# A change to a kernel

A Trainium2 kernel in raw Bass. Each change is traced through the code before it is run; then its result is given, and at the end why.

## The inputs

From the reference program:

~~~python
kernel_name = 'mk_recurrent_d2_jaxref_r8_0e49ab'
~~~

The reference program's inputs, by name, type and shape:

~~~text
L0_attn_x: float32 [4, 1024, 128]
L0_attn_w_attn: float32 [384, 128]
L0_attn_w_proj: float32 [128, 128]
L0_ffn_weight: float32 [128, 128]
L0_ffn_alpha: float32 [1]
L0_ffn_bias: float32 [128]
L1_attn_W_in: float32 [384, 128]
L1_attn_W_out: float32 [128, 128]
L1_ffn_router_w: float32 [8, 128]
L1_ffn_router_b: float32 [8]
L1_ffn_w1: float32 [8, 512, 128]
L1_ffn_b1: float32 [8, 512]
L1_ffn_w2: float32 [8, 128, 512]
L1_ffn_b2: float32 [8, 128]
L1_ffn_ln_w: float32 [128]
L1_ffn_ln_b: float32 [128]
~~~

## The kernel

This version passes the check below. Parts that the changes do not touch are left out, as marked.

~~~python
from contextlib import ExitStack
import concourse.bass as bass
import numpy as np
from concourse import mybir
F32 = mybir.dt.float32
F16 = mybir.dt.float16
BF16 = mybir.dt.bfloat16
ALU = mybir.AluOpType
ACT = mybir.ActivationFunctionType
AX = mybir.AxisListType
P = 128
B, T, C = 4, 1024, 128
NT = B * T // P
TAUS = T // P
H, D = 16, 8
W = 64
NG = 4
NPAIR = H // 2
VW = 32
EPS0 = 1e-5
IL = 4
NEG = -1e30
ORD = 5
SW = C + H
E, FF = 8, 512
FB = FF // P
CHEB1, CHEB2 = 7, 8
_ALPHA = np.arange(1, ORD + 2, dtype=np.float32) ** -1.5
_BETA = np.cumsum(_ALPHA[::-1])[::-1][1:].astype(np.float32)
BETA = [float(v) for v in _BETA / _BETA.sum()]
INV = float(D) ** -0.5
CLIP = 1.0 - 1e-6
R1, R2, R3, R4, R5 = (b ** 0.5 for b in BETA)
C3, C4, C5 = 4 * R3 / R1, 8 * R4, 16 * R5 / R1
SQUARED = (C3 ** 0.5) / R1
PARTS = [(0, 0), (1, 0), (0, 1)]
SLOT = 512
BLK = SLOT // P
PASSES = (2 * B * T - E) // SLOT + E
LEAD = 8
GATE = 5
assert LEAD + PASSES < NT
TCOLS = E * E + E + PASSES
class Tile:
    def __init__(self, t, m):
        self.static = isinstance(t, int)
        if self.static:
            t, m = (4 * t + m) // 4, (4 * t + m) % 4
        self.t, self.m = t, m
        self.batch = m % 4
        self.tau = t + m // 4
        self.index = t * 4 + m
        self.exists = not self.static or 0 <= self.index < NT
        self.first = self.static and self.tau == 0
    def before(self, lag):
        return Tile(self.t, self.m - lag)
    def count(self, per, k):
        return self.t * (4 * per) + (self.m * per + k)
class Stage:
    def __init__(self, sem, per=1):
        self.sem, self.per = sem, per
    def wait(self, engine, tile, k=None):
        if tile.static and tile.index < 0:
            return
        k = self.per if k is None else k
        if tile.static and tile.index >= NT:
            tile, k = Tile(TAUS - 1, 3), self.per
        engine.wait_ge(self.sem, tile.count(self.per, k))
def pipeline(engine, step, lags):
    for n in range(8):
        step(Tile(0, n))
    with engine.Fori(2, TAUS) as t:
        for k in range(4):
            step(Tile(t, k))
    for n in range(lags):
        step(Tile(TAUS, n))
def keys_steps(c):
    return CHEB1 * c - min(c, B)
def after(engine, sem, value):
    if value > 0:
        engine.wait_ge(sem, value)
def turn(engine, sem):
    engine.sem_inc(sem, 1)
def program(nc, x, proj_w, ffn_w, alpha, bias0, out_w, rope, eye, win_max, win_exp, pair_sel,
            router_w, router_b, cheb_w, cheb_out_w, tri, descend, earlier, slot_tab, experts_w, b1, b2, ln_w, ln_b, out):
    ctx = ExitStack()
    with ctx:
        def sb(name, shape, dt=F32):
            return ctx.enter_context(nc.sbuf_tensor(name, shape, dt))
        def bank(name, shape, dt=F32):
            return ctx.enter_context(nc.psum_tensor(name, shape, dt))
        def sem(name):
            return ctx.enter_context(nc.semaphore(name))
        def stage(name, per=1):
            return Stage(sem(name), per)
        x_all = sb("x_all", [P, NT, C])
        xn1_all = sb("xn1_all", [P, NT, C])
# ... lines 98 to 111 left out
        half_sb = sb("half_sb", [P, 1])
        early = sb("early", [P, 24 * P])
        early1 = sb("early1", [P, 5 * ORD * SW])
        kt = early1[:, 13 * P:25 * P].bitcast(F16).rearrange("p (b g t) -> p b g t", b=4, g=NG)
        xn, xnt, xn1, xn1t = (early[:, 4 * P * i:4 * P * i + 4 * P].rearrange("p (b c) -> p b c", b=4) for i in range(4))
        pair_sb = early[:, 16 * P:20 * P].bitcast(BF16).rearrange("p (i c) -> p i c", i=NPAIR)
        mm_sb = early[:, 20 * P:24 * P].bitcast(BF16).rearrange("p (b c) -> p b c", b=4)
        wp = early1[:, 0:4 * C]
        wraw, wneg = early1[:, 4 * C:5 * C], early1[:, 5 * C:6 * C]
# ... lines 121 to 157 left out
        rn = sb("rn", [P, 3, E])
        owner_f = sb("owner_f", [1, PASSES, E])
        owner = sb("owner", [1, PASSES], mybir.dt.int32)
        slots = sb("slots", [P, 2, NT], mybir.dt.int32)
        x16 = sb("x16", [P, NT, 2 * C], F16)
# ... lines 163 to 171 left out
        shift = sb("shift", [P, 3])
        kv = sb("kv", [P, 2, ORD * SW])
        pr = sb("pr", [P, ORD, SW])
        nd, oc, oct_ = yts[:, 0:SW], yn, ynt
        dn = sb("dn", [P, 2, H])
        stats2 = sb("stats2", [P, B, 6])
        mv2 = sb("mv2", [P, 2, B, 2])
        rstd2 = sb("rstd2", [P, 2, 2, B])
        eps2_sb = sb("eps2_sb", [P, B])
        m_ps = [bank(f"m_ps{i}", [P, NG, P]) for i in range(2)]
        e_ps = [bank(f"e_ps{i}", [P, 2, 2 * P]) for i in range(2)]
        p_ps = bank("p_ps", [P, 4 * C])
        q_ps = bank("q_ps", [P, 2 * NG, P], F16)
        t_ps = bank("t_ps", [P, 4, P])
        y_ps = bank("y_ps", [P, 4, P])
        tb_ps = t_ps[:, :, :].rearrange("p a b -> p (a b)").bitcast(BF16)
        carry = early[0:1, 0:B * ORD * SW].rearrange("p (b w) -> p b w", b=B)
        last_sb = early[:, 0:2 * ORD * SW].rearrange("p (b w) -> p b w", b=2)
        y2, e2, res0, acc0 = (xs[:, i, :, :, :].rearrange("p h s d -> p (h s d)").bitcast(F32).rearrange("p (b c) -> p b c", b=B)
                              for i in range(4))
        cheb = early1[:, :].rearrange("p (m j w) -> p j m w", m=5, j=ORD)
        xin, xg16 = (xs[:, 2 * i:2 * i + 2, :, :, :].rearrange("p b h s d -> p (b h s d)") for i in range(2))
        xin = xin.rearrange("p (i k c) -> p i k c", i=2, k=BLK)
        xg16 = xg16.rearrange("p (i s t) -> p i s t", i=2, s=2)
        ysb = rt[:, 0:4, :, :].rearrange("p k n e -> p (k n e)").rearrange("p (i k c) -> p i k c", i=2, k=BLK)
        s1_all = xn1t_all
        hid = [pexp[:, :, :, :].rearrange("p j a b -> p (j a b)"),
               vd[:, :, :, :, :].rearrange("p a b i w -> p (a b i w)")[:, 0:FB * B * P]]
        hid = [a.bitcast(F16).rearrange("p (s f t) -> p s f t", s=2, f=FB) for a in hid]
        gel = [rot[:, i, :, :].rearrange("p a b -> p (a b)") for i in range(2)] + \
              [qt[:, 2 * i:2 * i + 2, :, :].rearrange("p b g t -> p (b g t)").bitcast(F32) for i in range(2)]
        w16 = experts_sb[:, :, :].bitcast(F16).rearrange("p k (s c) -> p k s c", s=2)
        res1, acc1 = (gel[i].rearrange("p (b c) -> p b c", b=B) for i in range(2))
# ... lines 205 to 207 left out
        d_ps = [e_ps[i][:, :, :].rearrange("p a (h b) -> p (a h) b", b=P) for i in range(2)]
        cc_ps = [y_ps[:, :, :].rearrange("p a b -> p (a b)"), q_ps[:, :, :].rearrange("p a b -> p (a b)").bitcast(F32)]
        o_ps = p_ps[:, 3 * C:4 * C]
        xt_ps = t_ps[:, :, :].rearrange("p a b -> p (a b)").bitcast(F16)
        pos_ps = d_ps[0].rearrange("p b c -> p (b c)")
        xbuf = nc.dram_tensor("xbuf", (PASSES * SLOT, 2 * C), F16, kind="Internal").ap()
        ybuf = nc.dram_tensor("ybuf", (PASSES * SLOT, C), F32, kind="Internal").ap()
        s_carry = [sem(f"s_carry{b}") for b in range(B)]
        s_out = [sem(f"s_out{i}") for i in range(2)]
        s_late_weights = sem("s_late_weights")
# ... lines 218 to 291 left out
        s_y_copied = sem("s_y_copied")
        s_carry_copied = sem("s_carry_copied")
        s_oc_copied = sem("s_oc_copied")
        s_s1_copied = sem("s_s1_copied")
        s_cw_copied = sem("s_cw_copied")
        s_tanh = sem("s_tanh")
        s_keys = sem("s_keys")
        s_outs = sem("s_outs")
        s_biased = sem("s_biased")
# ... lines 301 to 309 left out
        def _(sp):
            xv = x.rearrange("b (t p) c -> p t b c", p=P)
            xo = x_all[:, :, :].rearrange("p (t b) c -> p t b c", b=B)
            weights = [(wp[:, 0:3 * C], proj_w), (wraw[:, :], ffn_w), (alpha_sb[:, :], alpha), (bias0_sb[:, :], bias0),
                       (wo[:, :], out_w), (rope_sb[:, :, :], rope), (eye_sb[:, :], eye), (rw[:, :], router_w),
                       (rb[:, :], router_b)]
            sp.dma_start(xo[:, 0, :, :], xv[:, 0, :, :]).then_inc(s_x[0], 16)
            for dst, src in weights:
                sp.dma_start(dst, src).then_inc(s_weights, 16)
            sp.dma_start(xo[:, 1, :, :], xv[:, 1, :, :]).then_inc(s_x[1], 16)
            for t in range(2, TAUS):
                sp.dma_start(xo[:, t, :, :], xv[:, t, :, :]).then_inc(s_x[2], 16)
            for dst, src in [(w_in[:, :], cheb_w), (w_out[:, :], cheb_out_w), (tri_sb[:, :], tri), (desc_sb[:, :], descend), (tab_sb[:, :], slot_tab),
                             (b1_sb[:, :, :], b1), (b2_sb[:, :], b2),
                             (lnw_sb[:, :], ln_w), (lnb_sb[:, :], ln_b)]:
                sp.dma_start(dst, src).then_inc(s_late_weights, 16)
            for e in range(E):
                k = slice(2 * FB * e, 2 * FB * e + 2 * FB)
                sp.dma_start(experts_sb[:, k, :], experts_w[:, k, :]).then_inc(s_experts, 16)
            sp.wait_ge(s_cleared, 1)
            for i in range(PASSES):
                sp.dma_start(xbuf[SLOT * i:SLOT * i + SLOT, :].rearrange("(k p) c -> p k c", p=P), zero_sb[:, :].unsqueeze(1).to_broadcast([P, BLK, 2 * C])).then_inc(s_zeroed, 16)
            def load_up(i):
                after(sp, s_gelu, 2 * FB * (i - 1))
                expert = sp.value_load(owner[0:1, i:i + 1], min_val=0, max_val=E - 1)
                sp.dma_start(wb1[:, i % 2, :, :, :], w16[:, bass.ds(expert * (2 * FB), FB), :, :]).then_inc(s_up_in[i % 2], 16)
                sp.dma_start(b1b[:, i % 2, :].unsqueeze(1), b1_sb[:, bass.ds(expert, 1), :]).then_inc(s_up_in[i % 2], 16)
            def load_down(i):
                after(sp, s_pass_done, i - 1)
                expert = sp.value_load(owner[0:1, i:i + 1], min_val=0, max_val=E - 1)
                sp.dma_start(wb2[:, i % 2, :, :, :], w16[:, bass.ds(expert * (2 * FB) + FB, FB), :, :]).then_inc(s_down_in[i % 2], 16)
            def load_rows(i):
                after(sp, s_rows_transposed, i - 1)
                sp.dma_start(xin[:, i % 2, :, :], xbuf[SLOT * i:SLOT * i + SLOT, :].rearrange("(k p) c -> p k c", p=P)).then_inc(s_rows_in[i % 2], 16)
            def carry_row(c):
                sp.wait_ge(s_carry_copied, c + 1)
                sp.dma_start(carry[0:1, c % B, :], last_sb[P - 1:P, c % 2, :]).then_inc(s_carry[c % B], 16)
            def store(i):
                sp.wait_ge(s_y_copied, i + 1)
                sp.dma_start(ybuf[SLOT * i:SLOT * i + SLOT, :].rearrange("(k p) c -> p k c", p=P), ysb[:, i % 2, :, :]).then_inc(s_rows_out[i % 2], 16)
            for c in range(LEAD - 1):
                carry_row(c)
            weights_split.wait(sp, Tile(TAUS - 1, 3))
            sp.wait_ge(s_owner, 1)
            for i in range(2):
                load_up(i)
                load_down(i)
            sp.wait_ge(s_scattered, 16 * 2 * NT)
            load_rows(0)
            load_rows(1)
            for c in range(LEAD - 1, NT):
                i = c - LEAD
                if -1 <= i < PASSES - 3:
                    load_rows(i + 3)
                if 0 <= i < PASSES - 2:
                    load_up(i + 2)
                if 0 < i <= PASSES:
                    store(i - 1)
                if c < NT - B:
                    carry_row(c)
                if 0 <= i < PASSES - 2:
                    load_down(i + 2)
            for n in range(TAUS):
                sp.wait_ge(s_result, n + 1)
                sp.dma_start(out.rearrange("b (t p) c -> p t b c", p=P)[:, n, :, :], res[n % 2]).then_inc(s_out[n % 2], 16)
            sp.wait_ge(s_out[0], 16 * TAUS // 2)
            sp.wait_ge(s_out[1], 16 * TAUS // 2)
        @block.gpsimd
        def _(pool):
            pool.dma_start(eye16_sb[:, :], eye).then_inc(s_masks, 16)
            pool.dma_start(eyeb_sb[:, :], eye).then_inc(s_masks, 16)
            pool.dma_start(winm_sb[:, :, :], win_max).then_inc(s_masks, 16)
            pool.dma_start(pair_sb[:, :, :], pair_sel).then_inc(s_masks, 16)
            pool.dma_start(early_sb[:, :], earlier).then_inc(s_masks, 16)
            for b in range(4):
                pool.dma_start(mm_sb[0:W, b, :], win_exp).then_inc(s_masks, 16)
            def step(head):
                n, l3, l4 = (head.before(i) for i in (1, 4, 6))
                if l4.exists:
                    xn1_ready.wait(pool, l4)
                    turn(pool, s_turn_pool)
                    nc.gpsimd.tensor_copy(xn1_all[:, l4.index, :].rearrange("p (a b) -> p a b", b=IL), xn1[:, l4.batch, :].rearrange("p (b a) -> p a b", b=IL)).then_inc(xn1_stored.sem, 1)
                    turn(pool, s_turn_pool)
                    nc.gpsimd.tensor_copy(x16[:, l4.index, 0:C].rearrange("p (a b) -> p a b", b=IL), xn1[:, l4.batch, :].rearrange("p (b a) -> p a b", b=IL)).then_inc(xn1_stored.sem, 1)
                    xn1_stored.wait(pool, l4, 2)
                    turn(pool, s_turn_pool)
                    nc.gpsimd.tensor_tensor(x16[:, l4.index, C:2 * C], xn1_all[:, l4.index, :], x16[:, l4.index, 0:C], ALU.subtract).then_inc(xn1_stored.sem, 1)
                    xn1t_copied.wait(pool, l4)
                    turn(pool, s_turn_pool)
                    nc.gpsimd.tensor_copy(xn1t_all[:, l4.index, :], xn1t[:, l4.batch, :]).then_inc(xn1_stored.sem, 1)
                if n.exists:
                    weighted.wait(pool, n.before(4))
                    values_placed.wait(pool, n.before(4))
                    turn(pool, s_turn_pool)
                    nc.gpsimd.tensor_copy(vd[:, n.batch, 0, :, :], vd[:, n.batch, 2, :, :]).then_inc(values_kept.sem, 1)
                    high_ready.wait(pool, n)
                    qk_transposed.wait(pool, n.before(4))
                    turn(pool, s_turn_pool)
                    nc.gpsimd.tensor_copy(xs[:, n.batch, 0:H, 2, :], xs[:, n.batch, 0:H, 0, :]).then_inc(parts_doubled.sem, 1)
                    turn(pool, s_turn_pool)
                    nc.gpsimd.tensor_copy(xs[:, n.batch, H:2 * H, 1, :], xs[:, n.batch, H:2 * H, 0, :]).then_inc(parts_doubled.sem, 1)
                if head.exists:
                    stats_ready.wait(pool, head)
                    turn(pool, s_turn_pool)
                    nc.gpsimd.tensor_scalar(rstd[:, head.batch, 0:1], mv[:, head.batch, 1:2], EPS0, None, ALU.add).then_inc(rstd_ready.sem, 1)
                    rstd_ready.wait(pool, head, 1)
                    nc.gpsimd.tensor_tensor(rstd[:, head.batch, 1:2], rstd[:, head.batch, 0:1], half_sb[:, 0:1], ALU.pow).then_inc(rstd_ready.sem, 1)
                if l3.exists:
                    if l3.static and l3.index == 0:
                        pool.wait_ge(s_experts, 16 * E)
                    blocks = bass.ds(l3.index * 2, 2)
                    weights_split.wait(pool, l3.before(1))
                    turn(pool, s_turn_pool)
                    nc.gpsimd.tensor_copy(split_sb[:, :, 0, :], experts_sb[:, blocks, :]).then_inc(weights_split.sem, 1)
                    weights_split.wait(pool, l3, 1)
                    turn(pool, s_turn_pool)
                    nc.gpsimd.tensor_tensor(split_sb[:, :, 1, :], experts_sb[:, blocks, :], split_sb[:, :, 0, :], ALU.subtract).then_inc(weights_split.sem, 1)
                    weights_split.wait(pool, l3, 2)
                    turn(pool, s_turn_pool)
                    nc.gpsimd.tensor_copy(w16[:, blocks, :, :], split_sb[:, :, :, :]).then_inc(weights_split.sem, 1)
                    gate_steps.wait(pool, l3, 8)
                    turn(pool, s_turn_pool)
                    nc.gpsimd.tensor_scalar(rstd1[:, l3.batch, 0:1], mv1[:, l3.batch, 1:2], 1.0 / C, EPS0, ALU.mult, ALU.add).then_inc(rstd1_ready.sem, 1)
                    rstd1_ready.wait(pool, l3, 1)
                    nc.gpsimd.tensor_tensor(rstd1[:, l3.batch, 1:2], rstd1[:, l3.batch, 0:1], half_sb[:, 0:1], ALU.pow).then_inc(rstd1_ready.sem, 1)
            pipeline(pool, step, 6)
            def scatter(n):
                for k in range(2):
                    nc.gpsimd.indirect_dma_start(xbuf, bass.IndirectOffsetOnAxis(ap=slots[:, k, n:n + 1], axis=0), x16[:, n, :], None).then_inc(s_scattered, 16)
            def low_parts(i):
                for f in range(FB):
                    pool.wait_ge(s_gelu, 2 * (FB * i + f) + 2)
                    after(pool, s_pass_done, i - 1)
                    nc.gpsimd.tensor_tensor(hid[i % 2][:, 1, f, :], gel[f], hid[i % 2][:, 0, f, :], ALU.subtract).then_inc(s_low, 1)
            def gather(n):
                for b in range(B):
                    for k in range(2):
                        nc.gpsimd.indirect_dma_start(yg[:, 2 * (B * n + b) + k, :], None, ybuf,
                                                     bass.IndirectOffsetOnAxis(ap=slots[:, k, B * n + b:B * n + b + 1], axis=0)).then_inc(s_gathered[n], 16)
            def deviation(n):
                pool.wait_ge(s_spread, B * (n + 1))
                nc.gpsimd.tensor_tensor(rstd2[:, n % 2, 0, :], mv2[:, n % 2, :, 1], eps2_sb[:, :], ALU.add).then_inc(s_rstd2, 1)
                pool.wait_ge(s_rstd2, 2 * n + 1)
                nc.gpsimd.tensor_tensor(rstd2[:, n % 2, 1, :], rstd2[:, n % 2, 0, :], half_sb[:, 0:1].to_broadcast([P, B]), ALU.pow).then_inc(s_rstd2, 1)
            pool.wait_ge(xn1_stored.sem, 4 * NT)
            pool.wait_ge(s_zeroed, 16 * PASSES)
            pool.wait_ge(s_slots, 1)
            for n in range(NT):
                scatter(n)
            for i in range(PASSES):
                low_parts(i)
            pool.wait_ge(s_rows_out[0], 16 * ((PASSES + 1) // 2))
            pool.wait_ge(s_rows_out[1], 16 * (PASSES // 2))
            gather(0)
            gather(1)
            for n in range(TAUS):
                deviation(n)
                if n + 2 < TAUS:
                    gather(n + 2)
        @block.scalar
        def _(act):
            def step(head):
                n, l2, l3, l4 = (head.before(i) for i in (1, 3, 4, 6))
                def exponentials(j):
                    scored.wait(act, l2, j + 1)
                    weighted.wait(act, l2.before(1), j + 1)
                    nc.scalar.activation(pexp[:, j, :, :], e_ps[j % 2][:, :, :], ACT.Exp,
                                         scale=float(D) ** -0.5).then_inc(exp_ready.sem, 1)
                if l3.exists:
                    gate_in_ready.wait(act, l3)
                    gate_steps.wait(act, l3.before(1), 1)
                    nc.scalar.activation(ez[:, :], z[:, l3.batch, :], ACT.Tanh, scale=0.5).then_inc(gate_exp_ready.sem, 1)
                if l2.exists:
                    exponentials(0)
                xn_transposed.wait(act, n)
                if l4.exists:
                    xn1_transposed.wait(act, l4)
                    routed.wait(act, l4.before(2))
                    xn1_stored.wait(act, l4.before(2))
                    nc.scalar.copy(xn1t[:, l4.batch, :], t_ps[:, 0, :]).then_inc(xn1t_copied.sem, 1)
                if n.exists:
                    projected.wait(act, n.before(4))
                    nc.scalar.copy(xnt[:, n.batch, :], t_ps[:, 1, :]).then_inc(xnt_copied.sem, 1)
                if l2.exists:
                    exponentials(1)
                if n.exists:
                    gate_in_ready.wait(act, n)
                    values_kept.wait(act, n)
                    for blk in range(2):
                        for a in range(2):
                            src = p_ps[W * blk:W * blk + W, 2 * C:3 * C].rearrange("p (i a d) -> p i a d", a=2, d=D)
                            nc.scalar.copy(vd[W * a:W * a + W, n.batch, 1 + blk, :, 9 * a:9 * a + D],
                                           src[:, :, a, :]).then_inc(values_placed.sem, 1)
                    rotated.wait(act, n, 4)
                    qk_transposed.wait(act, n.before(4))
                    parts_doubled.wait(act, n.before(4))
                    nc.scalar.copy(xs[:, n.batch, :, 0, :],
                                   rot[:, n.batch % 2, 0, :].rearrange("p (h d) -> p h d", d=D)).then_inc(high_ready.sem, 1)
                if l2.exists:
                    exponentials(2)
                if l3.exists:
                    yn_transposed.wait(act, l3)
                    out_projected.wait(act, l3.before(1))
                    nc.scalar.copy(ynt[:, :], t_ps[:, 3, :]).then_inc(ynt_copied.sem, 1)
                if l2.exists:
                    exponentials(3)
                if n.exists:
                    scored.wait(act, n.before(4))
                    qk_copied.wait(act, n.before(4))
                    nc.scalar.copy(kt[:, n.batch, :, 0:W], kt[:, n.batch, :, P:W + P]).then_inc(qk_copied.sem, 1) if not n.first else \
                        nc.scalar.copy(kt[:, n.batch, :, 0:W], kt[:, n.batch, :, 0:W]).then_inc(qk_copied.sem, 1)
                    qk_transposed.wait(act, n)
                    nc.scalar.copy(qt[:, n.batch, :, :], q_ps[:, 0:NG, :]).then_inc(qk_copied.sem, 1)
                    qk_copied.wait(act, n, 1)
                    nc.scalar.copy(kt[:, n.batch, :, W:W + P], q_ps[:, NG:2 * NG, :]).then_inc(qk_copied.sem, 1)
                if l2.exists:
                    weighted.wait(act, l2)
                    y_transposed.wait(act, l2.before(1))
                    nc.scalar.copy(yts[:, :], y_ps[:, 0:2, :].rearrange("p a b -> p (a b)")).then_inc(yt_copied.sem, 1)
            act.wait_ge(s_cleared, 1)
            nc.scalar.activation(ez[:, 0:1], ones_sb[:, 0:1], ACT.Exp)
# ... lines 531 to 539 left out
            def v_copy(c):
                act.wait_ge(s_projected2, c + 1)
                after(act, s_keys, keys_steps(c - 1) if c > 1 else 0)
                nc.scalar.copy(vs[:, c % 2, :], p_ps[:, 2 * C:3 * C]).then_inc(s_v_copied, 1)
            def polynomials(c):
                t = cheb[:, :, c % 3:4 + c % 2:3 + c % 2 - c % 3, :]
                act.wait_ge(s_clipped, c + 1)
                after(act, s_keys, keys_steps(c - 1) + 3 if c else 0)
                nc.scalar.activation(poly[:, 0, :, :], t[:, 0, :, 0:C], ACT.Square, scale=SQUARED).then_inc(s_squares, 1)
                act.wait_ge(s_squares, c + 1)
                nc.scalar.activation(poly[:, 1, :, :], poly[:, 0, :, :], ACT.Square, scale=C5 ** 0.5 / C3, bias=shift[:, 1:2])
                nc.scalar.activation(poly[:, 2, :, :], poly[:, 0, :, :], ACT.Square, scale=C4 ** 0.5 / C3, bias=shift[:, 2:3])
                nc.scalar.activation(t[:, 1, :, 0:C], poly[:, 0, :, :], ACT.Identity, scale=2 * R2 / C3, bias=shift[:, 0:1]).then_inc(s_poly, 1)
            def last_copy(c):
                if not 0 <= c < NT - B:
                    return
                act.wait_ge(s_outs, CHEB2 * c + 2)
                if c >= 2:
                    act.wait_ge(s_carry[(c - 2) % B], 16 * ((c - 2) // B + 1))
                nc.scalar.copy(last_sb[96:P, c % 2, 0:3 * SW], cc_ps[0][96:P, 0:3 * SW])
                nc.scalar.copy(last_sb[96:P, c % 2, 3 * SW:5 * SW], cc_ps[1][96:P, 0:2 * SW]).then_inc(s_carry_copied, 1)
            def oc_copy(c):
                act.wait_ge(s_oc_transposed, c + 1)
                after(act, s_projected_out, c)
                nc.scalar.copy(oct_[:, :], o_ps).then_inc(s_oc_copied, 1)
            def s1_copy(c):
                act.wait_ge(s_projected_out, c + 1)
                nc.scalar.mul(s1_all[:, c, :], o_ps, 0.5).then_inc(s_s1_copied, 1)
            def gelus(i, f):
                if not 0 <= i < PASSES:
                    return
                g = FB * i + f
                act.wait_ge(s_hidden, g + 1)
                after(act, s_low, g - FB + 1)
                if f == 0:
                    act.wait_ge(s_up_in[i % 2], 32 * (i // 2 + 1))
                nc.scalar.activation(gel[f], u_ps[f % 2], ACT.Gelu, bias=b1b[:, i % 2, f:f + 1]).then_inc(s_gelu, 1)
                after(act, s_pass_done, i - 1)
                nc.scalar.activation(hid[i % 2][:, 0, f, :], u_ps[f % 2], ACT.Gelu, bias=b1b[:, i % 2, f:f + 1]).then_inc(s_gelu, 1)
            def rows_copy(i):
                if not 0 <= i < PASSES:
                    return
                act.wait_ge(s_rows_transposed, i + 1)
                after(act, s_hidden, FB * (i - 1))
                nc.scalar.copy(xg16[:, i % 2, :, :].rearrange("p s t -> p (s t)"), xt_ps).then_inc(s_rows_copied, 1)
            def y_copy(i):
                if not 0 <= i < PASSES:
                    return
                act.wait_ge(s_pass_done, i + 1)
                after(act, s_rows_out[i % 2], 16 * (i // 2))
                nc.scalar.copy(ysb[:, i % 2, :, :], d_ps[i % 2]).then_inc(s_y_copied, 1)
            v_copy(0)
            v_copy(1)
            polynomials(0)
            polynomials(1)
            for c in range(NT):
                i = c - LEAD
                last_copy(c - 1)
                if c:
# ... lines 599 to 616 left out
            def cw_copy(n):
                act.wait_ge(s_cw_transposed, n + 1)
                after(act, s_bias_summed, n - 1)
                nc.scalar.copy(cwt[:, n % 2, :, :], m_ps[n % 2][0:E, :, :]).then_inc(s_cw_copied, 1)
            cw_copy(0)
            cw_copy(1)
# ... lines 623 to 628 left out
        def _(pe):
# ... lines 630 to 634 left out
            def window(n, j):
                c = j // 2
                ps = m_ps[j % 2]
                maxima_ready.wait(pe, n.before(1), 3 + j) if j < 2 else maxima_ready.wait(pe, n, j - 1)
                nc.tensor.matmul(ps[:, :, :], eyeb_sb[:, :], winm_sb[:, :, :], start=True, stop=True)
                if n.first and c == 0:
                    nc.tensor.matmul(ps[:, :, 0:W], eyeb_sb[:, :], hide_sb[:, :, :], start=False, stop=True, skip_group_check=True)
# ... lines 642 to 654 left out
            def offsets(n, j):
                jp, gg = j // 2, j % 2
                ps = e_ps[j % 2]
                maxima_placed.wait(pe, n)
                exp_ready.wait(pe, n.before(1), 3 + j) if j < 2 else exp_ready.wait(pe, n, j - 1)
                for i in range(2):
                    nc.tensor.matmul(ps[:, i, :], pair_sb[:, jp * NG + 2 * gg + i, :], mm_sb[:, n.batch, :],
                                     start=i == 0, stop=True, skip_group_check=True)
                    if n.first:
                        nc.tensor.matmul(ps[:, i, P:P + W], eyeb_sb[:, :], hide_sb[:, 0, :], start=False, stop=True, skip_group_check=True)
# ... lines 665 to 697 left out
            def step(head):
# ... lines 699 to 748 left out
                if n.exists:
# ... lines 750 to 752 left out
                    qk_copied.wait(pe, l1)
                    if n.static and n.index == 0:
                        pe.wait_ge(s_masks, 16 * 9)
                    for i in range(2 * NG):
# ... lines 757 to 782 left out
            def count():
                pe.wait_ge(s_route_steps, 12 + 1)
                pe.wait_ge(s_masks, 16 * 9)
                columns = ms[:, :, :].rearrange("p n e -> p (n e)")
                nc.tensor.matmul(pos_ps[:, 0:(NT + 1) * E], early_sb[:, :], columns, start=True, stop=False)
                for k in range(1, NT + 1):
                    last = nc.tensor.matmul(pos_ps[:, k * E:(NT + 1) * E], onesb_sb[:, :], columns[:, 0:(NT + 1 - k) * E],
                                            start=False, stop=k == NT)
                last.then_inc(s_counted, 1)
            def project(c):
                after(pe, s_v_copied, c)
                after(pe, s_clipped, c)
                after(pe, s_s1_copied, c - 2)
                nc.tensor.matmul(p_ps[:, 0:3 * C], xn1t_all[:, c, :], w_in[:, :], start=True, stop=True).then_inc(s_projected2, 1)
            def sums(c):
                pe.wait_ge(s_keys, keys_steps(c + 1))
                after(pe, s_outs, CHEB2 * (c - 1) + 2 if c else 0)
                after(pe, s_carry_copied, min(c, NT - B))
                nc.tensor.matmul(cc_ps[0][:, 0:3 * SW], tri_sb[:, :], kv[:, c % 2, 0:3 * SW], start=True, stop=True)
                nc.tensor.matmul(cc_ps[1][:, 0:2 * SW], tri_sb[:, :], kv[:, c % 2, 3 * SW:5 * SW], start=True, stop=True).then_inc(s_summed, 1)
            def transpose_out(c):
                pe.wait_ge(s_outs, CHEB2 * (c + 1))
                pe.wait_ge(s_v_copied, min(c + 3, NT))
                pe.wait_ge(s_clipped, min(c + 3, NT))
                after(pe, s_s1_copied, c)
                nc.tensor.transpose(o_ps, oc[:, :], eye_sb[:, :]).then_inc(s_oc_transposed, 1)
            def project_out(c):
                pe.wait_ge(s_oc_copied, c + 1)
                nc.tensor.matmul(o_ps, oct_[:, :], w_out[:, :], start=True, stop=True).then_inc(s_projected_out, 1)
            def transpose_rows(i):
                if not 0 <= i < PASSES:
                    return
                pe.wait_ge(s_rows_in[i % 2], 16 * (i // 2 + 1))
                after(pe, s_rows_copied, i)
                for part in range(2):
                    for k in range(BLK):
                        at = part * SLOT + k * P
                        last = nc.tensor.transpose(xt_ps[:, at:at + P], xin[:, i % 2, k, part * C:part * C + C], eye16_sb[:, :])
                last.then_inc(s_rows_transposed, 1)
            def up(i, f):
                if not 0 <= i < PASSES:
                    return
                g = FB * i + f
                after(pe, s_gelu, 2 * (g - 1))
                pe.wait_ge(s_rows_copied, i + 1)
                pe.wait_ge(s_up_in[i % 2], 32 * (i // 2 + 1))
                for k, (a, b) in enumerate(PARTS):
                    last = nc.tensor.matmul(u_ps[f % 2], wb1[:, i % 2, f, a, :], xg16[:, i % 2, b, :], start=k == 0, stop=k == len(PARTS) - 1)
                last.then_inc(s_hidden, 1)
            def down(i, b):
                if not 0 <= i < PASSES:
                    return
                pe.wait_ge(s_low, FB * (i + 1))
                pe.wait_ge(s_down_in[i % 2], 16 * (i // 2 + 1))
                after(pe, s_y_copied, i - 1)
                for f in range(FB):
                    for k, (w, x) in enumerate(PARTS):
                        last = nc.tensor.matmul(d_ps[i % 2][:, b, :], hid[i % 2][:, x, f, b * P:b * P + P], wb2[:, i % 2, f, w, :],
                                                start=f == 0 and k == 0, stop=f == FB - 1 and k == len(PARTS) - 1)
                if b == BLK - 1:
                    last.then_inc(s_pass_done, 1)
# ... lines 844 to 850 left out
            for c in range(NT):
                i = c - LEAD
                if i == -1:
                    pe.wait_ge(s_slots, 1)
# ... lines 855 to 862 left out
                down(i, 1)
                sums(c)
                if c + 2 < NT:
                    project(c + 2)
# ... lines 867 to 874 left out
            def bias_terms(n):
                after(pe, s_cw_copied, n - 1)
                for b in range(B):
                    last = nc.tensor.transpose(m_ps[n % 2][0:E, b, :], cw[:, B * n + b, :], eye_sb[:, :])
                last.then_inc(s_cw_transposed, 1)
                pe.wait_ge(s_cw_copied, n + 1)
                after(pe, s_biased, n - 1)
                for b in range(B):
                    last = nc.tensor.matmul(d_ps[n % 2][:, b, :], cwt[:, n % 2, b, :], b2_sb[:, :], start=True, stop=True)
                last.then_inc(s_bias_summed, 1)
            pe.wait_ge(s_gelu, 2 * FB * PASSES)
            pe.wait_ge(s_y_copied, PASSES)
            for n in range(TAUS):
                bias_terms(n)
        @block.vector
        def _(dve):
# ... lines 891 to 905 left out
            dve.wait_ge(s_weights, 16 * 9)
            nc.vector.tensor_reduce(wsum[:, 0:1], wraw[:, :], AX.X, ALU.add, apply_absolute_value=True).then_inc(s_ternary_steps, 1)
            dve.wait_ge(s_abs_summed, 1)
            nc.vector.tensor_scalar(wsum[:, 1:2], t_ps[:, 0, 0:1], 1.0 / (C * C), 0.7, ALU.mult, ALU.mult).then_inc(s_ternary_steps, 1)
# ... lines 910 to 915 left out
            def maxima(n, j):
                max_scored.wait(dve, n, j + 1)
                max_transposed.wait(dve, n.before(4))
                nc.vector.tensor_reduce(mneg[:, n.batch, j // 2, (j % 2) * NG:(j % 2) * NG + NG], m_ps[j % 2][:, :, :],
                                        AX.X, ALU.max, negate=True).then_inc(maxima_ready.sem, 1)
            def step(head):
                n, l1, l3, l4 = (head.before(i) for i in (1, 2, 4, 6))
# ... lines 923 to 1002 left out
                if l3.exists:
# ... lines 1004 to 1012 left out
                    gate_steps.wait(dve, l3, 7)
                    nc.vector.tensor_reduce(mv1[:, l3.batch, 1:2], sg[:, :], AX.X, ALU.add).then_inc(gate_steps.sem, 1)
            for n in range(8):
                step(Tile(0, n))
# ... lines 1017 to 1023 left out
            def link(ins):
                route[0] += 1
                ins.then_inc(s_route_steps, 1)
                dve.wait_ge(s_route_steps, route[0])
            def wide(ap):
                return ap.unsqueeze(2).to_broadcast([P, NT, E])
            logits_ready.wait(dve, Tile(TAUS, 0))
            dve.wait_ge(s_late_weights, 16 * 9)
            steps = tab_sb[:, 0:E].unsqueeze(1).to_broadcast([P, E, E])
            lower = tab_sb[:, E:E + E * E].rearrange("p (a b) -> p a b", b=E)
            passes = tab_sb[0:1, E + E * E:TCOLS].unsqueeze(2).to_broadcast([1, PASSES, E])
            left = logits[:, :, :]
            for k in range(2):
                link(nc.vector.tensor_reduce(rs[:, 2 * k, :], left, AX.X, ALU.max))
                link(nc.vector.tensor_tensor(rt[:, 0, :, :], left, wide(rs[:, 2 * k, :]), ALU.is_equal))
                link(nc.vector.tensor_tensor(rt[:, 1, :, :], rt[:, 0, :, :], desc_sb[:, :].unsqueeze(1).to_broadcast([P, NT, E]), ALU.mult))
                link(nc.vector.tensor_reduce(rs[:, 1, :], rt[:, 1, :, :], AX.X, ALU.max))
                link(nc.vector.tensor_tensor(rt[:, 2 + k, :, :], rt[:, 1, :, :], wide(rs[:, 1, :]), ALU.is_equal))
                if k == 0:
# ... lines 1043 to 1051 left out
            link(nc.vector.tensor_tensor(cells, totals, steps, ALU.is_gt))
            link(nc.vector.tensor_reduce(rn[:, 0, :], cells, AX.X, ALU.add))
            link(nc.vector.tensor_tensor(cells, rn[:, 0, :].unsqueeze(1).to_broadcast([P, E, E]), lower, ALU.mult))
            link(nc.vector.tensor_reduce(rn[:, 1, :], cells, AX.X, ALU.add))
            link(nc.vector.tensor_scalar(rn[:, 2, :], rn[:, 1, :], float(SLOT), None, ALU.mult))
            link(nc.vector.tensor_tensor(rt[:, 0, :, :], pos_ps[:, 0:NT * E].rearrange("p (n e) -> p n e", e=E),
                                         rn[:, 2, :].unsqueeze(1).to_broadcast([P, NT, E]), ALU.add))
            for k in range(2):
                link(nc.vector.tensor_tensor(rt[:, 1, :, :], rt[:, 0, :, :], rt[:, 2 + k, :, :], ALU.mult))
                link(nc.vector.tensor_reduce(rs[:, k, :], rt[:, 1, :, :], AX.X, ALU.add))
            nc.vector.tensor_copy(slots[:, :, :], rs[:, 0:2, :]).then_inc(s_slots, 1)
            link(nc.vector.tensor_tensor(rn[:, 2, :], rn[:, 1, :], rn[:, 0, :], ALU.add))
            link(nc.vector.tensor_tensor(owner_f[:, :, :], rn[0:1, 2, :].unsqueeze(1).to_broadcast([1, PASSES, E]), passes, ALU.is_le))
            link(nc.vector.tensor_reduce(rk[0:1, 0:PASSES], owner_f[:, :, :], AX.X, ALU.add))
            nc.vector.tensor_scalar(owner[:, :], rk[0:1, 0:PASSES], float(E - 1), None, ALU.min).then_inc(s_owner, 1)
            def weights_of_two():
                dve.wait_ge(s_route_exp, 1)
                link(nc.vector.tensor_scalar(rs[:, 6, :], rs[:, 5, :], 1.0, None, ALU.add))
                link(nc.vector.reciprocal(rs[:, 7, :], rs[:, 6, :]))
                link(nc.vector.tensor_tensor(rs[:, 6, :], rs[:, 5, :], rs[:, 7, :], ALU.mult))
                link(nc.vector.tensor_tensor(rt[:, 2, :, :], rt[:, 2, :, :], wide(rs[:, 7, :]), ALU.mult))
                link(nc.vector.tensor_tensor(rt[:, 3, :, :], rt[:, 3, :, :], wide(rs[:, 6, :]), ALU.mult))
                link(nc.vector.tensor_tensor(cw[:, :, :], rt[:, 2, :, :], rt[:, 3, :, :], ALU.add))
                link(nc.vector.memset(eps2_sb[:, :], 1e-12))
            def clip(c):
                dve.wait_ge(s_v_copied, c + 1)
                t = cheb[:, :, c % 3:4 + c % 2:3 + c % 2 - c % 3, :]
                nc.vector.tensor_scalar(t[:, 0, :, 0:C], p_ps[:, 0:2 * C].rearrange("p (a c) -> p a c", a=2), R1 * CLIP, -R1 * CLIP,
                                        ALU.min, ALU.max).then_inc(s_clipped, 1)
            def cheb_keys(c):
                at = [keys_steps(c)]
                def done(ins, wait=True):
                    at[0] += 1
                    ins.then_inc(s_keys, 1)
                    if wait:
                        dve.wait_ge(s_keys, at[0])
                dve.wait_ge(s_poly, c + 1)
                t = cheb[:, :, c % 3:4 + c % 2:3 + c % 2 - c % 3, :]
                sums = kv[:, c % 2, :].rearrange("p (j w) -> p j w", w=SW)
                done(nc.vector.tensor_scalar(t[:, 3, :, 0:C], poly[:, 2, :, :], -R4, None, ALU.add), False)
                done(nc.vector.scalar_tensor_tensor(t[:, 2, :, 0:C], poly[:, 0, :, :], -0.75 * C3, t[:, 0, :, 0:C], ALU.add, ALU.mult), False)
                done(nc.vector.scalar_tensor_tensor(t[:, 4, :, 0:C], poly[:, 1, :, :], -0.078125 * C5, t[:, 0, :, 0:C], ALU.add, ALU.mult))
                after(dve, s_summed, c - 1)
                done(nc.vector.tensor_tensor(sums[:, :, 0:C], t[:, :, 1, 0:C], vs[:, c % 2, :].unsqueeze(1).to_broadcast([P, ORD, C]), ALU.mult), False)
                done(nc.vector.tensor_reduce(sums[:, :, C:SW], t[:, :, 1, 0:C].rearrange("p j (h d) -> p j h d", d=D), AX.X, ALU.add), c >= B)
                if c >= B:
                    dve.wait_ge(s_carry[c % B], 16 * (c // B))
                    done(nc.vector.tensor_tensor(kv[0:1, c % 2, :], kv[0:1, c % 2, :], carry[0:1, c % B, :], ALU.add), False)
                done(nc.vector.tensor_reduce(t[:, :, 0, C:SW], t[:, :, 0, 0:C].rearrange("p j (h d) -> p j h d", d=D), AX.X, ALU.add), False)
                assert at[0] == keys_steps(c + 1)
            def cheb_out(c):
                at = [CHEB2 * c]
                def done(ins, wait=True):
                    at[0] += 1
                    ins.then_inc(s_outs, 1)
                    if wait:
                        dve.wait_ge(s_outs, at[0])
                q = cheb[:, :, c % 3, :]
                dve.wait_ge(s_keys, keys_steps(c + 1))
                dve.wait_ge(s_summed, c + 1)
                done(nc.vector.tensor_tensor(pr[:, 0:3, :], q[:, 0:3, :], cc_ps[0][:, 0:3 * SW].rearrange("p (j w) -> p j w", w=SW), ALU.mult), False)
                done(nc.vector.tensor_tensor(pr[:, 3:5, :], q[:, 3:5, :], cc_ps[1][:, 0:2 * SW].rearrange("p (j w) -> p j w", w=SW), ALU.mult))
                done(nc.vector.tensor_tensor(pr[:, 0:2, :], pr[:, 0:2, :], pr[:, 2:4, :], ALU.add))
                done(nc.vector.tensor_tensor(nd[:, :], pr[:, 0, :], pr[:, 1, :], ALU.add))
                done(nc.vector.tensor_tensor(nd[:, :], nd[:, :], pr[:, 4, :], ALU.add))
                done(nc.vector.tensor_scalar(dn[:, 0, :], nd[:, C:SW], 1e-7, None, ALU.add))
                done(nc.vector.reciprocal(dn[:, 1, :], dn[:, 0, :]))
                after(dve, s_oc_transposed, c)
                done(nc.vector.tensor_tensor(oc[:, :].rearrange("p (h d) -> p h d", d=D), nd[:, 0:C].rearrange("p (h d) -> p h d", d=D),
                                             dn[:, 1, :].unsqueeze(2).to_broadcast([P, H, D]), ALU.mult))
                assert at[0] == CHEB2 * (c + 1)
            clip(0)
            clip(1)
# ... lines 1125 to 1152 left out
            def gate(n):
                at = [GATE * n]
                def done(ins):
                    at[0] += 1
                    ins.then_inc(s_gate, 1)
                    dve.wait_ge(s_gate, at[0])
                a, m, r = acc[n % 2], mv2[:, n % 2, :, :], res[n % 2]
                dve.wait_ge(s_rstd2, 2 * n + 2)
                for b in range(B):
                    last = nc.vector.tensor_scalar(y2[:, b, :], a[:, b, :], m[:, b, 0:1], rstd2[:, n % 2, 1, b:b + 1], ALU.subtract, ALU.mult)
                done(last)
                done(nc.vector.tensor_tensor(y2[:, :, :], y2[:, :, :], lnw_sb[:, :].unsqueeze(1).to_broadcast([P, B, C]), ALU.mult))
                done(nc.vector.tensor_tensor(y2[:, :, :], y2[:, :, :], lnb_sb[:, :].unsqueeze(1).to_broadcast([P, B, C]), ALU.add))
                after(dve, s_out[n % 2], 16 * (n // 2))
                done(nc.vector.tensor_tensor(r, y2[:, :, :], s1_all[:, B * n:B * n + B, :], ALU.mult))
                dve.wait_ge(s_tanh, n + 1)
                done(nc.vector.scalar_tensor_tensor(r, e2[:, :, :], 1.0, r, ALU.add, ALU.mult))
                nc.vector.tensor_tensor(r, r, x_all[:, B * n:B * n + B, :], ALU.add).then_inc(s_result, 1)
                assert at[0] == GATE * (n + 1)
# ... lines 1172 to 1177 left out
def constants():
# ... lines 1179 to 1184 left out
    before, own = np.where(k >= q, 0, NEG), np.where(k <= q, 0, NEG)
    win_max = np.tile(np.concatenate([before, own], 1)[:, None, :], (2, NG, 1))
# ... lines 1187 to 1194 left out
    return {"rope": np.ascontiguousarray(rope), "eye": np.eye(P, dtype=f), "win_max": win_max.astype(f),
            "win_exp": win_exp.astype(f), "pair_sel": sel.astype(f),
            "tri": np.triu(np.ones((P, P), f)), "descend": np.tile(np.arange(E, 0, -1).astype(f), (P, 1)),
            "earlier": np.triu(np.ones((P, P), f), 1), "slot_tab": np.tile(tab.astype(f), (P, 1))}
def kernel(L0_attn_x, L0_attn_w_attn, L0_attn_w_proj, L0_ffn_weight, L0_ffn_alpha, L0_ffn_bias, L1_attn_W_in,
# ... lines 1200 to 1209 left out
    def rows(a):
        return np.tile(np.asarray(a)[None, :], (P, 1))
# ... lines 1212 to 1231 left out
    for name, a in arrays.items():
        given[f"in_{name}"] = a = np.ascontiguousarray(a)
        args[name] = nc.dram_tensor(f"in_{name}", a.shape, mybir.dt.from_np(a.dtype), kind="ExternalInput").ap()
    args["out"] = nc.dram_tensor("out_0", (B, T, C), F32, kind="ExternalOutput").ap()
# ... lines 1236 to 1238 left out
~~~

## The check

Each version is built for the chip and then run in the instruction-level simulator with its race detector on. The run must end, and the outputs must be finite and agree with the reference within bounds. A version can fail by a data race, a semaphore race, a deadlock, NaN or inf, wrong values, a read of memory that it has not written, or a refusal by the build. The simulator fills memory that was never written with NaN and refuses most reads of bytes that still belong to an earlier tile.

## Change 1, to the kernel above

~~~diff
--- before.py
+++ after.py
@@ -24,7 +24,7 @@
 SW = C + H
 E, FF = 8, 512
 FB = FF // P
-CHEB1, CHEB2 = 7, 8
+CHEB1, CHEB2 = 6, 8
 _ALPHA = np.arange(1, ORD + 2, dtype=np.float32) ** -1.5
 _BETA = np.cumsum(_ALPHA[::-1])[::-1][1:].astype(np.float32)
 BETA = [float(v) for v in _BETA / _BETA.sum()]
@@ -75,7 +75,7 @@
     for n in range(lags):
         step(Tile(TAUS, n))
 def keys_steps(c):
-    return CHEB1 * c - min(c, B)
+    return CHEB1 * c
 def after(engine, sem, value):
     if value > 0:
         engine.wait_ge(sem, value)
@@ -185,8 +185,7 @@
         t_ps = bank("t_ps", [P, 4, P])
         y_ps = bank("y_ps", [P, 4, P])
         tb_ps = t_ps[:, :, :].rearrange("p a b -> p (a b)").bitcast(BF16)
-        carry = early[0:1, 0:B * ORD * SW].rearrange("p (b w) -> p b w", b=B)
-        last_sb = early[:, 0:2 * ORD * SW].rearrange("p (b w) -> p b w", b=2)
+        last_sb = early[:, 0:B * ORD * SW].rearrange("p (b w) -> p b w", b=B)
         y2, e2, res0, acc0 = (xs[:, i, :, :, :].rearrange("p h s d -> p (h s d)").bitcast(F32).rearrange("p (b c) -> p b c", b=B)
                               for i in range(4))
         cheb = early1[:, :].rearrange("p (m j w) -> p j m w", m=5, j=ORD)
@@ -341,14 +340,9 @@
             def load_rows(i):
                 after(sp, s_rows_transposed, i - 1)
                 sp.dma_start(xin[:, i % 2, :, :], xbuf[SLOT * i:SLOT * i + SLOT, :].rearrange("(k p) c -> p k c", p=P)).then_inc(s_rows_in[i % 2], 16)
-            def carry_row(c):
-                sp.wait_ge(s_carry_copied, c + 1)
-                sp.dma_start(carry[0:1, c % B, :], last_sb[P - 1:P, c % 2, :]).then_inc(s_carry[c % B], 16)
             def store(i):
                 sp.wait_ge(s_y_copied, i + 1)
                 sp.dma_start(ybuf[SLOT * i:SLOT * i + SLOT, :].rearrange("(k p) c -> p k c", p=P), ysb[:, i % 2, :, :]).then_inc(s_rows_out[i % 2], 16)
-            for c in range(LEAD - 1):
-                carry_row(c)
             weights_split.wait(sp, Tile(TAUS - 1, 3))
             sp.wait_ge(s_owner, 1)
             for i in range(2):
@@ -365,8 +359,6 @@
                     load_up(i + 2)
                 if 0 < i <= PASSES:
                     store(i - 1)
-                if c < NT - B:
-                    carry_row(c)
                 if 0 <= i < PASSES - 2:
                     load_down(i + 2)
             for n in range(TAUS):
@@ -436,8 +428,14 @@
             def scatter(n):
                 for k in range(2):
                     nc.gpsimd.indirect_dma_start(xbuf, bass.IndirectOffsetOnAxis(ap=slots[:, k, n:n + 1], axis=0), x16[:, n, :], None).then_inc(s_scattered, 16)
+            def add_carry(c):
+                pool.wait_ge(s_keys, keys_steps(c) + 5)
+                pool.wait_ge(s_carry_copied, c - B + 1)
+                pool.dma_start(kv[0:1, c % 2, :], last_sb[P - 1:P, c % B, :], accum_op=ALU.add).then_inc(s_carry[c % B], 16)
             def low_parts(i):
                 for f in range(FB):
+                    if f == 2:
+                        add_carry(i + LEAD)
                     pool.wait_ge(s_gelu, 2 * (FB * i + f) + 2)
                     after(pool, s_pass_done, i - 1)
                     nc.gpsimd.tensor_tensor(hid[i % 2][:, 1, f, :], gel[f], hid[i % 2][:, 0, f, :], ALU.subtract).then_inc(s_low, 1)
@@ -456,6 +454,8 @@
             pool.wait_ge(s_slots, 1)
             for n in range(NT):
                 scatter(n)
+                if n % 4 == 1 and 4 * 3 < n < 4 * 7:
+                    add_carry(n // 4 + 1)
             for i in range(PASSES):
                 low_parts(i)
             pool.wait_ge(s_rows_out[0], 16 * ((PASSES + 1) // 2))
@@ -554,10 +554,9 @@
                 if not 0 <= c < NT - B:
                     return
                 act.wait_ge(s_outs, CHEB2 * c + 2)
-                if c >= 2:
-                    act.wait_ge(s_carry[(c - 2) % B], 16 * ((c - 2) // B + 1))
-                nc.scalar.copy(last_sb[96:P, c % 2, 0:3 * SW], cc_ps[0][96:P, 0:3 * SW])
-                nc.scalar.copy(last_sb[96:P, c % 2, 3 * SW:5 * SW], cc_ps[1][96:P, 0:2 * SW]).then_inc(s_carry_copied, 1)
+                after(act, s_carry[c % B], 16 * (c // B))
+                nc.scalar.copy(last_sb[96:P, c % B, 0:3 * SW], cc_ps[0][96:P, 0:3 * SW])
+                nc.scalar.copy(last_sb[96:P, c % B, 3 * SW:5 * SW], cc_ps[1][96:P, 0:2 * SW]).then_inc(s_carry_copied, 1)
             def oc_copy(c):
                 act.wait_ge(s_oc_transposed, c + 1)
                 after(act, s_projected_out, c)
@@ -798,6 +797,7 @@
                 pe.wait_ge(s_keys, keys_steps(c + 1))
                 after(pe, s_outs, CHEB2 * (c - 1) + 2 if c else 0)
                 after(pe, s_carry_copied, min(c, NT - B))
+                after(pe, s_carry[c % B], 16 * (c // B))
                 nc.tensor.matmul(cc_ps[0][:, 0:3 * SW], tri_sb[:, :], kv[:, c % 2, 0:3 * SW], start=True, stop=True)
                 nc.tensor.matmul(cc_ps[1][:, 0:2 * SW], tri_sb[:, :], kv[:, c % 2, 3 * SW:5 * SW], start=True, stop=True).then_inc(s_summed, 1)
             def transpose_out(c):
@@ -1093,10 +1093,7 @@
                 done(nc.vector.scalar_tensor_tensor(t[:, 4, :, 0:C], poly[:, 1, :, :], -0.078125 * C5, t[:, 0, :, 0:C], ALU.add, ALU.mult))
                 after(dve, s_summed, c - 1)
                 done(nc.vector.tensor_tensor(sums[:, :, 0:C], t[:, :, 1, 0:C], vs[:, c % 2, :].unsqueeze(1).to_broadcast([P, ORD, C]), ALU.mult), False)
-                done(nc.vector.tensor_reduce(sums[:, :, C:SW], t[:, :, 1, 0:C].rearrange("p j (h d) -> p j h d", d=D), AX.X, ALU.add), c >= B)
-                if c >= B:
-                    dve.wait_ge(s_carry[c % B], 16 * (c // B))
-                    done(nc.vector.tensor_tensor(kv[0:1, c % 2, :], kv[0:1, c % 2, :], carry[0:1, c % B, :], ALU.add), False)
+                done(nc.vector.tensor_reduce(sums[:, :, C:SW], t[:, :, 1, 0:C].rearrange("p j (h d) -> p j h d", d=D), AX.X, ALU.add), False)
                 done(nc.vector.tensor_reduce(t[:, :, 0, C:SW], t[:, :, 0, 0:C].rearrange("p j (h d) -> p j h d", d=D), AX.X, ALU.add), False)
                 assert at[0] == keys_steps(c + 1)
             def cheb_out(c):
~~~

### Trace

1. The hunks in order.
 - `CHEB1` goes 7 to 6. It sets how many `s_keys` increments a chunk makes.
 - `keys_steps(c)` loses `- min(c, B)`.
 - `carry` goes. `last_sb` grows from 2 to `B` slots in `early`.
 - SP loses `carry_row` and both of its call sites.
 - Pool gains `add_carry(c)`: waits on `s_keys` and `s_carry_copied`, then an accumulating DMA from `last_sb` into `kv[0:1, c % 2, :]`, incrementing `s_carry[c % B]`.
 - It is called in `low_parts` at `f == 2` and inside the scatter loop.
 - `last_copy` indexes `c % B` and waits on `s_carry[c % B]`.
 - PE `sums(c)` gains a wait on `s_carry[c % B]`.
 - `cheb_keys` loses the carry wait and the addition on VectorE.

2. Constants. `NT = 4 * 1024 // 128` = 32 and `B` = 4. `SLOT` = 512, so `PASSES = (8192 - 8) // 512 + 8` = 15 + 8 = 23. `LEAD` = 8. The assert reads 31 < 32 and holds. `ORD * SW` = 5 * 144 = 720.

3. Key counts. `cheb_keys(c)` now has these `done` calls: three polynomial operations, the products into `kv`, the key sums into `kv`, and the query sums. That is 6 for every c, with the `c >= B` branch gone, so `at[0]` ends at 6c + 6 = `keys_steps(c+1)`. The assert holds at c = 0, 4 and 31. In `polynomials(c)`, `keys_steps(c - 1) + 3` still names the third operation of chunk c-1. In `v_copy`, `keys_steps(c - 1)` still means chunk c-2 is complete, which is the last reader of the same `vs` slot. The renumbering closes.

4. Space and aliasing. `last_sb` takes 4 * 720 = 2880 of the 3072 columns of `early`. Columns 1440 to 2879 on partitions 96 to 127 are new ground, over `pair_sb` and part of `mm_sb`. Could a PE read of the masks still be pending? `last_copy(0)` waits for `s_outs` of 2, which follows `s_summed` from `sums(0)`; PE issues that after its window steps, and the Trainium skill says matmuls start and complete in program order. Pool loaded `pair_sb` and `mm_sb[0:W]`, and PE waited `s_masks` of 144 before using them. No access stays open there.

5. Is the new DMA legal? It is issued from GpSimd with an add, and both sides are F32. The Trainium skill ties accumulate during a DMA to SWDGE, which is the GpSimd path. The source is partition 127 and the destination partition 0, with one row of 720 elements each, so no destination element repeats. The operands are accepted by that rule.

6. Does the accumulate have company on its bytes? The skill warns that the destination is read and written later with nothing held in between. `pool.wait_ge(s_keys, keys_steps(c) + 5)` puts it after the fifth key operation, and operations 4 and 5 are the two writers of `kv`. The sixth writes `t[:, :, 0, C:SW]`, not `kv`. The matmuls of `sums(c)` wait for `16 * (c // B)` on `s_carry[c % B]`: for c = 4 that is 16 on `s_carry[0]`, the full increment of `add_carry(4)`. The next writer of the same `kv` half, chunk c+2, waits `s_summed` of c+1, hence after `sums(c)`. The access is fenced on both sides.

7. Slots of `last_sb`. `add_carry(c)` reads slot c % 4, filled by `last_copy(c - 4)`; its wait `s_carry_copied >= c - 3` is the count after that copy. For c = 4 the value is 1. `last_copy(4)` overwrites slot 0 after `s_carry[0]` reaches 16, the completed read of `add_carry(4)`. For c = 27 it waits `s_carry[3]` of 96, from chunks 7, 11, 15, 19, 23 and 27. Increments on one semaphore lie four chunks apart and each is passed by a `sums` wait before the next, so no two can fill one wait.

8. Does blocking Pool inside the scatters form a cycle? SP's `load_rows(0)` needs all 64 scatters, so pass 0 waits for `add_carry(7)`. That needs key operation 5 of chunk 7 and four carry copies. Chunk 7's keys need `s_summed` of 6, and the projection of chunk 7 is issued in PE iteration 5. Neither needs pass 0 in the printed lines. For passes, `add_carry(8 + i)` sits before `low_parts(i)` is finished, and the keys of chunk 8 + i need `sums(7 + i)`. Where PE places `up` and most of `down` is left out (lines 855 to 874), so that interleaving cannot be fully checked; nothing printed shows a cycle.

9. Which chunks receive an `add_carry` call? In the scatter loop, `n % 4 == 1 and 4 * 3 < n < 4 * 7` admits n = 13, 17, 21, 25. `n // 4 + 1` gives chunks 4, 5, 6, 7. In `low_parts(i)`, `f == 2` happens once per pass and calls `add_carry(i + LEAD)`. The loop `for i in range(PASSES)` runs i = 0 to 22, so chunks 8 to 30: first trip 8, middle trip i = 11 gives 19, last trip gives 30.

10. Which chunks are waited for? PE runs `for c in range(NT)` with `sums(c)` at loop level, so c reaches 31. At c = 31, `after(pe, s_carry[c % B], 16 * (c // B))` is a wait on `s_carry[3]` for 16 * 7 = 112. Increments on `s_carry[3]` come from chunks 7, 11, 15, 19, 23, 27, which is 6 * 16 = 96. Chunk 31 would be the seventh.

11. Can anything else raise it? SP's `carry_row`, the old source of `s_carry`, is removed entirely. The diff adds only two call sites, and Pool's printed text after `low_parts` goes to `s_rows_out` waits, gathers and deviations, with no further `add_carry`. The old version issued its carry rows for c = 0 to 27, seven per batch, so the last chunk of batch 3 was served; now it is not. Chunks 28, 29 and 30 receive 112 on semaphores 0, 1 and 2 through i = 20, 21, 22.

12. Consequence. PE stops in `sums(31)`, so `s_summed` never reaches 32. `cheb_out(31)` waits `s_summed` of 32, and PE never reaches `bias_terms`. The block cannot end. This holds on every schedule, since the count is short whatever the timing.

13. Weighing. The new accumulate into `kv` is ordered, legal and correctly counted for chunks 4 to 30. The certain fault is the missing call for chunk 31, with 96 against 112 on `s_carry[3]`. No race or wrong value was found that would come first. The forecast is a hang at the last chunk.

Verdict before the run: it deadlocks (chance of passing: 3 in 100).

### Result

The version deadlocked.

~~~text
DeadlockException: Deadlock detected!
simulate(): machine quiescent with 22 timeline(s) still parked — deadlock:
  core 0 I-11843: parked on SemWait { wait: SyncWait { sync_type: semaphore, id: 180, ant_name: Some("s_summed"), wait_mode: sem_ge_imm, wait_value: Some(32), wait_reg: None }, receive_overhead_ns: 7 }
  core 0 I-1281: parked on SemWait { wait: SyncWait { sync_type: semaphore, id: 208, ant_name: Some("s_result"), wait_mode: sem_ge_imm, wait_value: Some(1), wait_reg: None }, receive_overhead_ns: 0 }
  core 0 I-2613: parked on SemWait { wait: SyncWait { sync_type: semaphore, id: 206, ant_name: Some("s_spread"), wait_mode: sem_ge_imm, wait_value: Some(4), wait_reg: None }, receive_overhead_ns: 35 }
[cut]
~~~

## Trying a fix

Steps 9 to 12 found this fault: the message's `s_summed` wait for 32 is `cheb_out(31)` behind the stopped `sums(31)`. The repair must supply `add_carry(NT - 1)`; after the last `low_parts`, before the `s_rows_out` waits, it keeps chunk order. The message is cut after three waits.

~~~diff
--- before.py
+++ after.py
@@ -459,4 +459,5 @@
             for i in range(PASSES):
                 low_parts(i)
+            add_carry(NT - 1)
             pool.wait_ge(s_rows_out[0], 16 * ((PASSES + 1) // 2))
             pool.wait_ge(s_rows_out[1], 16 * (PASSES // 2))
~~~

The seventh accumulate brings `s_carry[3]` to 112. It needs `s_keys` of 191, `s_carry_copied` of 28 and the end of `low_parts(22)`. `down(22, 1)` already needs those low parts before `sums(30)`, and chunk 31's keys need only `s_summed` of 30, so no new cycle shows. Slot 3 then holds chunk 27 and is not overwritten. The remaining risk is a fault in the tail that the hang hid, or one in left-out lines. Chance of passing: 85 in 100.

The patched version passed the check.

The run confirms that the one missing call was what hung this version, and that no further fault stops it in the simulator; it was not run on a chip. The patch cures the fault: the seventh carry is really added. It gives up no part of the change. The forecast's "need only `s_summed` of 30" is false: `cheb_keys(31)` also waits for `s_poly` of 32.

## Why change 1 failed

The rule is in the code: a `wait_ge` ends only when its semaphore has reached the value that the wait names. Before the change SP issued one carry row for every chunk that had a consumer. The semaphore wait is in the program itself, so a chip would be expected to hang too; not run.

The trace in hindsight. The forecast was right. Steps 9 to 11 decided it.

Step 7 holds, but it does not name the waits behind its order. Pool does not wait for `sums(c)` directly; the order comes from `s_keys`, since keys of chunk c + 4 wait on `s_summed` of c + 3.

Step 8 rested partly on left-out lines of the PE loop. The patched version, which keeps the same blocking `add_carry` calls, settles in the simulator that they form no cycle. Step 8 is also one off: by the printed `after(dve, s_summed, c - 1)`, the keys of chunk 8 + i need `s_summed` of 7 + i, which is `sums(6 + i)`, not `sums(7 + i)`; the order of the VectorE loop around it is left out.

Step 4's list is short: columns 1440 to 2047 of `early` lie over `xn1` and `xn1t` too, and it did not check their readers. The patched version keeps that layout and no fault showed there in the simulator.

To carry over. When work moves from a loop over all chunks into loops with other bounds, list the chunk indices that each call site covers and compare the increments that they give, per semaphore, with the last value that a consumer waits for.
